# A change to a kernel

A Trainium2 kernel in raw Bass. Each change is traced through the code before it is run; then its result is given, and at the end why.

## The inputs

From the reference program:

~~~python
kernel_name = 'mk_macaron_d2_jaxref_r8_ed6a13'
~~~

The reference program's inputs, by name, type and shape:

~~~text
L0_attn_x: float32 [4, 256, 256]
L0_attn_Wq: float32 [2048, 256]
L0_attn_Wk: float32 [512, 256]
L0_attn_Wv: float32 [512, 256]
L0_attn_Wo: float32 [256, 2048]
L0_ffn_w_gate_up: float32 [2048, 256]
L0_ffn_w_down: float32 [256, 1024]
L1_attn_W_qkv: float32 [768, 256]
L1_attn_W_o: float32 [256, 256]
L1_ffn_gate_w: float32 [8, 256]
L1_ffn_w_gate: float32 [8, 256, 176]
L1_ffn_w_up: float32 [8, 256, 176]
L1_ffn_w_down: float32 [8, 176, 256]
L1_ffn_sw_gate: float32 [256, 704]
L1_ffn_sw_up: float32 [256, 704]
L1_ffn_sw_down: float32 [704, 256]
L1_ffn_shared_gate_w: float32 [256, 1]
~~~

## The kernel

This version passes the check below. Parts that the changes do not touch are left out, as marked.

~~~python
import math
from contextlib import ExitStack
import concourse.bass as bass
from concourse import mybir
P = 128
D = 256
KD = D // P
NB = 4
S = 256
TOK = NB * S
TT = TOK // P
HALF = TOK // 2
TPH = HALF // P
UPH = 2
INTER = 1024
JF = INTER // P
E, I_EXP, I_SH = 8, 176, 704
# ... lines 18 to 34 left out
RU = KV0 + H0
H1, DH1 = 16, 16
# ... lines 37 to 43 stand in the diff
SW = 2.0 ** 10
SH = 2.0 ** 5
SQ = 2.0 ** 4
SP = 2.0 ** 10
A_N, B_N, C_N, D_N = GLU + D, 4 * D, GLU, D
F32, F16, BF16, I32 = mybir.dt.float32, mybir.dt.float16, mybir.dt.bfloat16, mybir.dt.int32
ALU = mybir.AluOpType
ACT = mybir.ActivationFunctionType
AX = mybir.AxisListType
# ... lines 53 to 60 left out
def macaron(nc, x_in, wa_in, wb_in, wc_in, wd_in, wg_in, rope0_in, rope1_in, mask_in, idf_in,
            tri_in, sel_in, out):
    ds = bass.ds
    ctx = ExitStack()
    with ctx:
# ... lines 66 to 69 left out
        WA = sb("WA", [P, A_N * (JF + 1)], F32)
        WB = sb("WB", [P, B_N * (JF + 1)], F32)
# ... lines 72 to 83 left out
        X = sb("X", [P, TT, D], F32)
        XT = sb("XT", [P, 2, KD, TOK], F16)
        XN = sb("XN", [P, NB, 2, ROW], F32)
# ... lines 87 to 100 left out
        ARENA = sb("ARENA", [P, 4736], F32)
# ... lines 102 to 107 left out
        PT1 = ARENA[:, 1152:3456].bitcast(F16).rearrange("p (a s n) -> p a s n", a=6, s=2)
        ROUT = sb("ROUT", [P, 1536], F32)
# ... lines 110 to 137 left out
        MB1 = sb("MB1", [P, 2, 4], BF16)
        R1 = sb("R1", [P, 2, 4], F32)
        VB1 = WA[:, 0:TT * H1 * VC1].bitcast(F16).rearrange("p (s t h n) -> p s t h n", s=2, t=TT, h=H1)
# ... lines 141 to 148 stand in the diff
        XTB = WA[:, 5900:6412].bitcast(F16).rearrange("p (a s k t) -> p a s k t", a=2, s=2, k=KD)
        HTB = WA[0:KH, 6412:6924].bitcast(F16).rearrange("p (a s k t) -> p a s k t", a=2, s=2, k=2)
        YG = [w[:, 6928:8976].rearrange("p (u t k n) -> p u t k n", u=UPH, t=2, k=2) for w in (WA, WB)]
# ... lines 152 to 155 left out
        MASK = sb("MASK", [P, P], BF16)
        IDH = sb("IDH", [P, P], F16)
        IDB = sb("IDB", [P, P], BF16)
# ... lines 159 to 166 left out
        PS = ctx.enter_context(nc.psum_tensor("PS", [P, 8, 512], F32))
# ... lines 168 to 180 left out
        x_sum, bn_half, bn_done = sem("x_sum"), sem("bn_half"), sem("bn_done")
        var_scaled, rstd_done, xn_done = sem("var_scaled"), sem("rstd_done"), sem("xn_done")
        turned, turned_hi, turned_lo = sem("turned"), sem("turned_hi"), sem("turned_lo")
# ... lines 184 to 188 left out
        idx_done, table_done, x_part = sem("idx_done"), sem("table_done"), sem("x_part")
# ... lines 190 to 192 left out
        gathered = [sem(f"gathered{i}") for i in range(NB)]
# ... lines 194 to 206 left out
        qk1_in, v1_in, v1_hi, v1_lo = sem("qk1_in"), sem("v1_in"), sem("v1_hi"), sem("v1_lo")
        rope1_mul, rope1_sum, qk1_hi, qk1_lo = (sem(n) for n in ("rope1_mul", "rope1_sum", "qk1_hi", "qk1_lo"))
        q1_turned, k1_turned, q1_copied, k1_copied = (sem(n) for n in ("q1_turned", "k1_turned", "q1_copied", "k1_copied"))
        scores1, shift1_done, shifted1 = (sem(n) for n in ("scores1", "shift1_done", "shifted1"))
        exp1_done, pt1_hi, pt1_lo = (sem(n) for n in ("exp1_done", "pt1_hi", "pt1_lo"))
        pv1_done, recip1_done, o1_done, proj1_done = (sem(n) for n in ("pv1_done", "recip1_done", "o1_done", "proj1_done"))
        block = ctx.enter_context(nc.Block())
        def after(eng, semaphore, count):
            if not isinstance(count, int) or count > 0:
                eng.wait_ge(semaphore, count)
        TILES = [JF, JF, JS, JS]
        STEPS = [0, 2 * JF, 4 * JF, 4 * JF + 2 * JS, 4 * JF + 4 * JS]
# ... lines 219 to 231 stand in the diff
            hf = u // UPH
            if phase in GLU_OF:
                f = GLU_OF.index(phase)
                eng.wait_ge(down_done, steps_before(f, hf) + TILES[f])
            elif phase == 1:
                eng.wait_ge(proj_done, NS0 * hf + NS0 - 1 + u % UPH)
# ... lines 238 to 242 left out
            return slice(0, P // 2 if last_tile(f, j) else P)
        def weights(f):
# ... lines 245 to 251 stand in the diff
            return SIDE if (n, hf) == (6, 0) else 2 * hf
        def y_tiles(u, phase=None):
# ... lines 254 to 311 left out
        def run_glu(eng, f, hf, step, side, parts=(0, 99)):
# ... lines 313 to 335 left out
        P0, P1 = H0 // 2, H1 // 4
        N_CONST = 3
        def half_of(q, hf):
            return slice(hf * HALF, (hf + 1) * HALF)
# ... lines 340 to 359 stand in the diff
            return QT1B[0][:, pair, :] if pair < 3 else QT1B[1][:, pair - 3, :]
        def even_odd(hf):
            return KZ1[hf].rearrange("p (h e) t -> p h e t", e=2)
# ... lines 363 to 370 left out
        def _(sp):
            x3 = x_in.rearrange("b (t p) d -> p (b t) d", p=P)
            o3 = out.rearrange("b (t p) d -> p (b t) d", p=P)
            sp.dma_start(X[:, 0:TPH, :], x3[:, 0:TPH, :]).then_inc(dma_x[0], 16)
            sp.dma_start(WA[:, A_N:2 * A_N], wa_in[:, 0:A_N]).then_inc(dma_a[0], 16)
            sp.dma_start(WA[:, 2 * A_N:3 * A_N], wa_in[:, A_N:2 * A_N]).then_inc(dma_a[1], 16)
            sp.dma_start(X[:, TPH:, :], x3[:, TPH:, :]).then_inc(dma_x[1], 16)
# ... lines 378 to 380 left out
            for dst, src in ((ROPE0, rope0_in), (ROPE1, rope1_in), (TRI, tri_in)):
                sp.dma_start(dst.ap(), src).then_inc(dma_const, 16)
            sp.dma_start(WB[:, B_N:], wb_in).then_inc(dma_b[0], 16)
            sp.dma_start(WC[:, C_N:], wc_in[:, EXP_TILES * C_N:]).then_inc(dma_c, 16)
            for c, i0, n, e, at in pieces(I_EXP):
                raw = WE[:, (e + 1) * G_N:(e + 2) * G_N].rearrange("p (j n) -> p j n", j=4)
                side = wc_in[:, c * C_N:c * C_N + 2 * D].rearrange("p (j i) -> p j i", j=4)
                sp.dma_start(raw[:, :, at:at + n], side[:, :, i0:i0 + n]).then_inc(dma_g, 16)
            sp.wait_ge(rows_zero, 1)
            sp.wait_ge(base_set, 5)
            for table in XS:
                t3 = table.rearrange("(a p) d -> p a d", p=P)
                sp.dma_start(t3[:, :, 0:D + 1], ROUT[:, 0:D + 1].rearrange("p (o n) -> p o n", o=1)
                             .broadcast_to([P, ROWS // P, D + 1])).then_inc(dma_z, 16)
# ... lines 395 to 424 left out
        def _(pool):
# ... lines 426 to 432 left out
            def turn(n, hf, units=range(UPH)):
                for u in (UPH * hf + i for i in units):
                    c = norm_count(n, u)
                    pool.wait_ge(bn_done, 2 * c + 2)
                    pl.tensor_scalar(RSTD[:, u, 0, :], MV[:, u, :, 1], SX ** -2, EPS * SX ** -2,
                                     ALU.mult, ALU.add).then_inc(var_scaled, 1)
                    pool.wait_ge(var_scaled, c + 1)
                    pl.tensor_tensor(RSTD[:, u, 1, :], RSTD[:, u, 0, :], NHALF[:, :],
                                     ALU.pow).then_inc(rstd_done, 1)
# ... lines 442 to 497 left out
            def rope_sine(r, a):
                pool.wait_ge(rope_swap, 2 * r + 2)
                t2 = T2[:, a, :].rearrange("p (b t) -> p b t", b=2)
                pl.tensor_tensor(t2, t2, ROPE0[:, 1:2, :].broadcast_to([P, 2, S]), ALU.mult).then_inc(rope_sin, 1)
# ... lines 502 to 505 left out
            def step0(hf, p, x):
# ... lines 507 to 515 left out
                pl.tensor_tensor(pr, pr, rs.broadcast_to([P, 2, S]), ALU.mult).then_inc(norm_done, 1)
# ... lines 517 to 531 left out
            def rotated1(t):
                a = t % 2
                pool.wait_ge(rope1_mul, 3 * t + 3)
                pl.tensor_tensor(T1[:, a, :], T1[:, a, :], T2[:, a, :], ALU.add).then_inc(rope1_sum, 1)
            def q1_low(t):
# ... lines 537 to 579 stand in the diff
            pl.memset(ROUT[:, 0:D + 1], 0.0).then_inc(rows_zero, 1)
            pl.iota(IOT[:, :], [[1, 32]], base=0, channel_multiplier=0).then_inc(iota_done, 1)
            pl.iota(IDP[:, :], [[2 * P, ROWS // P + TT]], base=0, channel_multiplier=2).then_inc(iota_done, 1)
# ... lines 583 to 606 left out
            pool.wait_ge(x_sum, 3 * NB + UPH)
# ... lines 608 to 615 left out
        def _(act):
# ... lines 617 to 620 left out
            def split(c, raw, hi, lo, back):
# ... lines 622 to 629 stand in the diff
                                  ACT.Copy).then_inc(turned_hi, 1)
            def routing(n, hf):
                m = ROUTED.index((n, hf))
# ... lines 633 to 676 left out
            def step0(hf, p, x):
                st, r = NS0 * hf + 4 * p + x, RU * hf + KV0 + 2 * p
                more, before = not (isinstance(p, int) and p >= P0 - 1), not (isinstance(p, int) and p in (0, P0))
                if lagged(p, x, 2, P0):
                    act.wait_ge(pt_done, st - 1)
                    after(act, pv_done, st - 3)
                    bank = odd_bank(hf) + 1 if x % 2 else 6
                    sc.activation(PT0[:, x % 2, 0, :], PS[:, bank, :], ACT.Copy, scale=SP).then_inc(pt_hi, 1)
                if lagged(p, x, 0, P0):
                    act.wait_ge(shift_done, st + 1)
                    bank = odd_bank(hf) if x % 2 else 5
# ... lines 688 to 736 left out
            def values1_high(t):
                act.wait_ge(v1_in, t + 1)
                sc.activation(VB1[:, 0, t, :, 0:DH1], PS[:, v_bank(t), 0:D].rearrange("p (h n) -> p h n", n=DH1),
                              ACT.Copy, scale=SQ / (SX * SW)).then_inc(v1_hi, 1)
# ... lines 741 to 750 stand in the diff
                              ACT.Copy).then_inc(qk1_hi, 1)
            def queries1(t):
                act.wait_ge(q1_turned, t + 1)
                q = PS[:, q_bank(t), :].bitcast(F16).rearrange("p (h t) -> p h t", t=P)
                cols = ds(t % TPH * P, P)
                if t < TPH:
                    sc.activation(QT1A[:, :, cols], q, ACT.Copy).then_inc(q1_copied, 1)
                    return
                sc.activation(QT1B[0][:, :, cols], q[:, 0:3, :], ACT.Copy)
# ... lines 760 to 766 stand in the diff
                def tokens_high(b):
                    g = NBK * m + b
                    act.wait_ge(xb_turned, g + 1)
                    after(act, gu_done, g - 1)
# ... lines 771 to 792 left out
                for i in range(NBK + 2):
# ... lines 794 to 800 left out
                        tokens_high(i + 2)
# ... lines 802 to 821 stand in the diff
                    sc.activation(PT1[:, w % 6, 0, :], PS[:, bank, 0:384], ACT.Exp, bias=LNSP[:, :],
                                  scale=SC1 / SQ ** 2).then_inc(pt1_hi, 1)
# ... lines 824 to 846 stand in the diff
            split(*split_a(0))
            turn_high(0, 0)
# ... lines 849 to 876 left out
        def _(dve):
# ... lines 878 to 883 left out
            def part(ins):
                parts[0] += 1
                ins.then_inc(x_part, 1)
                return parts[0]
            def add_shared(m, u):
                y_ready(dve, 3 if m == 0 else 5, u)
                return [part(v.scalar_tensor_tensor(X[:, 2 * u + t, :], y_tiles(u)[:, t, :], SG[:, 2 * u + t:2 * u + t + 1],
                                                    X[:, 2 * u + t, :], ALU.mult, ALU.add)) for t in range(2)]
            def add_expert(u, k, t, done):
                dve.wait_ge(x_part, done)
                return v.scalar_tensor_tensor(X[:, 2 * u + t, :], YG[u // UPH][:, u % UPH, t, k, :],
# ... lines 895 to 902 stand in the diff
                        part(ins)
                ins.then_inc(x_sum, 1)
            def add_phase(phase, u):
# ... lines 906 to 909 left out
                v.scalar_tensor_tensor(X[:, 2 * u:2 * u + 2, :], y_tiles(u, phase), Y_SCALE[phase],
                                       X[:, 2 * u:2 * u + 2, :], ALU.mult, ALU.add).then_inc(x_sum, 1)
            def turn_add(n, u):
                if n:
                    add_phase(n - 1 if n < 5 else 4, u)
            def turn_variance(n, u):
                c, phase = norm_count(n, u), n - 1 if n < 5 else 4
                if n:
                    dve.wait_ge(x_sum, phase * NB + u + 1)
                else:
                    dve.wait_ge(dma_x[u // UPH], 16)
                for t in range(2):
                    v.bn_stats(BST[:, u, t, :], X[:, 2 * u + t, :]).then_inc(bn_half, 1)
                dve.wait_ge(bn_half, 2 * c + 2)
                for t in range(2):
                    v.bn_aggr(MV[:, u, t, :], BST[:, u, t, :]).then_inc(bn_done, 1)
            def turn_stats(n, hf, units=range(UPH)):
                for u in (UPH * hf + i for i in units):
                    turn_add(n, u)
                    turn_variance(n, u)
            def turn_norm(n, hf, units=range(UPH)):
                if n == 4:
                    dve.wait_ge(scattered[hf], 16 * 2 * TPH)
                for u in (UPH * hf + i for i in units):
                    dve.wait_ge(rstd_done, norm_count(n, u) + 1)
# ... lines 935 to 942 stand in the diff
                                    XT[:, 0, :, u * S:(u + 1) * S], ALU.subtract).then_inc(turned_lo, 1)
# ... lines 944 to 955 left out
            def routing_maxima(n, hf):
                l, m = RL[:, :, 0:E], RE[:, 2, :, 0:1]
                at = ROUTED.index((n, hf)) + 1
                if at == 1:
                    dve.wait_ge(dma_z, 64)
                dve.wait_ge(logits, at)
                link(v.tensor_scalar(RL[:, :, 0:GATES], PS[:, route_bank(n, hf), 0:TPH * 16].rearrange("p (t n) -> p t n", t=TPH)
                                     [:, :, 0:GATES], 1 / (SX * SW), None, ALU.mult))
                v.tensor_reduce(m, l, AX.X, ALU.max).then_inc(max_route, 1)
                dve.wait_ge(max_route, at)
# ... lines 966 to 986 left out
            def routing_slots(n, hf):
                at = ROUTED.index((n, hf)) + 1
                dve.wait_ge(prefixed, at)
                count = PS[:, route_bank(n, hf) + 1, 0:(TPH + 1) * E].rearrange("p (t e) -> p t e", e=E)
                ins = v.tensor_tensor(SLB, count[:, 0:TPH, :], K1024[:, :].rearrange("p (o e) -> p o e", o=1)
# ... lines 992 to 1214 left out
            def rotate1(t):
# ... lines 1216 to 1221 left out
                v.tensor_tensor(T1[:, a, :].rearrange("p (h n) -> p h n", n=DH1), ps.rearrange("p (h n) -> p h n", n=DH1),
                                ROPE1[:, t % 2:t % 2 + 1, 0, :].broadcast_to([P, 2 * H1, DH1]),
                                ALU.mult).then_inc(rope1_mul, 1)
                for e in range(2):
                    v.tensor_tensor(t2[:, :, :, e], p2[:, :, :, 1 - e],
                                    sn[:, :, :, e].broadcast_to([P, 2 * H1, DH1 // 2]),
                                    ALU.mult).then_inc(rope1_mul, 1)
            def values1_low(t):
                dve.wait_ge(v1_hi, t + 1)
                v.scalar_tensor_tensor(VB1[:, 1, t, :, 0:DH1],
                                       PS[:, v_bank(t), 0:D].rearrange("p (h n) -> p h n", n=DH1),
                                       SQ / (SX * SW), VB1[:, 0, t, :, 0:DH1], ALU.mult,
# ... lines 1234 to 1318 stand in the diff
            turn_stats(0, 0)
            turn_norm(0, 0)
            split(*split_a(0))
            dve.wait_ge(dma_mask, 16)
            v.tensor_copy(MASK[:, :], T3[:, 0:P]).then_inc(narrowed, 1)
# ... lines 1324 to 1333 left out
            v.tensor_scalar(K128[:, :], KB[:, 0:E], float(P), None, ALU.mult).then_inc(base_set, 1)
            v.tensor_scalar(K1024[:, :], KB[:, 0:E], float(TOK), None, ALU.mult).then_inc(base_set, 1)
# ... lines 1336 to 1364 left out
        def _(pe):
            te = nc.tensor
            def product(dst, left, right, first=True, last=True):
                for n, (a, b) in enumerate(PASSES):
# ... lines 1369 to 1378 stand in the diff
                        for k in range(KD):
                            src = O1S[:, 2 * u + t, k * P:(k + 1) * P] if n == 5 else XN[:, u, t, k * P:(k + 1) * P]
                            ins = te.transpose(PS[:, turn_bank(n, u), k * S + t * P:k * S + (t + 1) * P], src, IDF[:, :])
                    ins.then_inc(turned, 1)
# ... lines 1383 to 1385 left out
            def route_logits(n, hf):
                pe.wait_ge(turned_lo, turn_count(n, UPH * hf + 1) + 1)
# ... lines 1388 to 1395 left out
            def prefix(n, hf):
                at = ROUTED.index((n, hf)) + 1
                pe.wait_ge(sel_done, at)
                out8 = PS[:, route_bank(n, hf) + 1, 0:(TPH + 1) * E]
                mine = MSK[:, TPH * hf:TPH * hf + TPH, :]
                te.matmul(out8[:, 0:TPH * E], LOW[:, :], mine.rearrange("p t e -> p (t e)"), start=True, stop=False,
                          skip_group_check=True)
# ... lines 1403 to 1419 left out
            def glu(f, hf, tail, parts=(0, 99)):
                w, n = weights(f), GLU_TURN[f]
                tok = slice(hf * HALF, (hf + 1) * HALF)
                def step(f, hf, j, a):
                    st = steps_before(f, hf) + j
                    start = isinstance(j, int) and j == 0
                    if start:
                        pe.wait_ge(turned_lo, turn_count(n, UPH * hf + 1) + 1)
                    if (f, hf) == (0, 0):
# ... lines 1429 to 1435 stand in the diff
                        pe.wait_ge(he_done, NBK * (f - 1))
                    after(pe, gated, st if start else st - 1)
# ... lines 1438 to 1458 left out
                def side(f, hf, j):
# ... lines 1460 to 1570 left out
            def attention0(hf, n, th):
# ... lines 1572 to 1603 left out
                for x in range(4):
                    if x == 1:
                        pe.wait_ge(turned_lo, turn_count(n, UPH * th + 1) + 1)
# ... lines 1607 to 1614 left out
            def queries_keys1(t):
                for k in range(KD):
                    ins = product(PS[:, qkv_bank(t), :].rearrange("p (c n) -> p c n", c=2),
                                  lambda s: XT[:, s, k, ds(t * P, P)], lambda s: WD16[:, 3 * k:3 * k + 2, s, :],
                                  k == 0, k == KD - 1)
                ins.then_inc(qk1_in, 1)
            def values1(t):
                for k in range(KD):
                    ins = product(PS[:, v_bank(t), 0:D], lambda s: XT[:, s, k, ds(t * P, P)],
                                  lambda s: WD16[:, 3 * k + 2, s, :], k == 0, k == KD - 1)
                ins.then_inc(v1_in, 1)
# ... lines 1626 to 1686 stand in the diff
                                      lambda s: XT[:, s, k, (2 * u + t) * P:(2 * u + t + 1) * P],
                                      lambda s: WD16[:, 6 + k, s, :], k == 0, k == KD - 1)
                ins.then_inc(proj1_done, 1)
            def attention1():
                pe.wait_ge(ones_set, 2)
                wait_split(pe, W_ALL)
                pe.wait_ge(turned_lo, turn_count(4, 1) + 1)
                for t in range(2):
                    queries_keys1(t)
                    values1(t)
# ... lines 1697 to 1760 stand in the diff
            def left_down(f, hf):
# ... lines 1762 to 1815 left out
    side = lambda n, s: np.concatenate([t["L1_ffn_w_" + n].transpose(1, 0, 2).reshape(D, E * I_EXP), t["L1_ffn_sw_" + s]], axis=1)
# ... lines 1817 to 1842 left out
    for part in range(2):
# ... lines 1844 to 1860 left out
~~~

## The check

Each version is built for the chip and then run in the instruction-level simulator with its race detector on. The run must end, and the outputs must be finite and agree with the reference within bounds. A version can fail by a data race, a semaphore race, a deadlock, NaN or inf, wrong values, a read of memory that it has not written, or a refusal by the build. The simulator fills memory that was never written with NaN and refuses most reads of bytes that still belong to an earlier tile.

## Change 1, to the kernel above

~~~diff
--- before.py
+++ after.py
@@ -37,7 +37,7 @@
 SC1 = DH1 ** -0.5
 VC1 = DH1 + 1
 NG1 = H1
-UN = 2 * H1
+UNITS = 4 * H1
 BLK1 = 3
 EPS = 1e-5
 SX = 2.0 ** 6
@@ -141,8 +141,9 @@
         KZ1 = [KZ1A, WA[:, 4352:8448].bitcast(F16).rearrange("p (h t) -> p h t", t=HALF)]
         QT1B = [WA[:, 8448:9216].bitcast(F16).rearrange("p (h t) -> p h t", t=HALF),
                 ARENA[:, 3456:4736].bitcast(F16).rearrange("p (h t) -> p h t", t=HALF)]
-        QK1 = [x.bitcast(F16).rearrange("p (a h n) -> p a h n", a=2, h=2 * H1)
-               for x in (ARENA[:, 1024:3072], WB[:, 6912:8960])]
+        QK1 = [x.bitcast(F16).rearrange("p (h n) -> p h n", h=2 * H1)
+               for x in (ARENA[:, 1024:2048], ARENA[:, 2048:3072], ARENA[:, 3456:4480], ROUT[:, 0:1024],
+                         WB[:, 6928:7952], WB[:, 7952:8976], WB[:, 6928:7952], WB[:, 7952:8976])]
         O1S = WA[:, 2304:2304 + TT * D].rearrange("p (t n) -> p t n", t=TT)
         XB = WA[:, 4352:4352 + 3 * ROW].rearrange("p (i n) -> p i n", i=3)
         YB = WA[:, 5132:5900].rearrange("p (i n) -> p i n", i=3)
@@ -219,13 +220,14 @@
         GLU_TURN, GLU_OF = [0, 2, 3, 6], [0, 2, 3, 5]
         Y_SCALE = [0.5 / (SH * SW), 1.0 / (SQ * SW), 0.5 / (SH * SW), 0.5 / (SH * SW), 1.0 / (SQ * SW),
                    0.5 / (SH * SW)]
-        TURNS = [(n, h) for n in range(5) for h in range(2)] + [(5, 0), (6, 0), (5, 1), (6, 1)]
+        TURNS = [(n, u) for n in range(5) for u in range(NB)] + [(n, u) for u in range(UPH) for n in (5, 6)] + \
+            [(n, u) for n in (5, 6) for u in range(UPH, NB)]
         NORMS = [t for t in TURNS if t[0] != 5]
         ROUTED = [(3, 0), (3, 1), (6, 0), (6, 1)]
         def turn_count(n, u):
-            return UPH * TURNS.index((n, u // UPH)) + u % UPH
+            return TURNS.index((n, u))
         def norm_count(n, u):
-            return UPH * NORMS.index((n, u // UPH)) + u % UPH
+            return NORMS.index((n, u))
         def steps_before(f, hf):
             return STEPS[f] + hf * TILES[f]
         def y_ready(eng, phase, u):
@@ -245,7 +247,8 @@
             return WA16 if f < 2 else WC16
         SIDE = 6
         def turn_bank(n, u):
-            return SIDE + u % UPH if n == 5 or (n == 6 and u < UPH) or (n == 4 and u >= UPH) else u
+            side = {(4, 2): 7, (4, 3): 7, (5, 0): 7, (6, 0): 7, (5, 1): 6, (6, 1): 6, (5, 2): 7, (5, 3): 6}
+            return side.get((n, u), u)
         def output_bank(u):
             return SIDE + u if u < UPH else u
         def route_bank(n, hf):
@@ -340,20 +343,28 @@
         def odd_bank(hf):
             return 2 * (1 - hf)
         def unit(w):
-            return w // UN, w % UN // 2, w % 2
+            return w // H1, w % H1
+        def scores_bank(w):
+            return w % 2
         def keys_bank(w):
             return 4 + w % 2
-        def value1_bank(g):
-            return 2 + g % 2
+        def value1_bank(w):
+            return 2 + w // 2 % 2
         def qkv_bank(t):
-            return SIDE if t >= TPH else 4 + t % 2
+            return 4 + t if t < 2 else SIDE
         def v_bank(t):
-            return SIDE + 1 if t >= TPH else t % 2
+            return t if t < 2 else (SIDE + 1, SIDE)[t % 2]
         def q_bank(t):
-            return SIDE + 1 if t >= TPH else SIDE
-        K_BANK = SIDE + 1
-        Q_AT, V_AT, TQ_AT, TK_AT = (3, 9, 15, 20), (5, 14, 20, 25), (10, 16, 22, 27), (12, 18, 24, 29)
-        OUT_AT = UN + 5
+            return (SIDE, 4)[t] if t < 2 else (SIDE + 1, SIDE)[t % 2]
+        def k_bank(t):
+            return (SIDE + 1, 5)[t] if t < 2 else SIDE + 1
+        def hosted(w, first, second):
+            b, x = w // H1, w % H1
+            if not 0 <= b < 3 or x not in (first, second):
+                return []
+            return [2 * b + 2 + (x == second)]
+        def shifts(w):
+            return MB1[:, w // 2 % 2, 2 * (w % 2):2 * (w % 2) + 2]
         def queries_of(hf, pair):
             if hf == 0:
                 return QT1A[:, pair, :]
@@ -537,43 +548,36 @@
                 a = t % 2
                 pool.wait_ge(qk1_hi, 2 * t + 1)
                 t4 = T1[:, a, :].rearrange("p (h o n) -> p h o n", o=1, n=DH1)
-                q4 = QK1[t // TPH][:, a, 0:H1, :].rearrange("p h (c s n) -> p h c s n", c=2, s=2)
+                q4 = QK1[t][:, 0:H1, :].rearrange("p h (c s n) -> p h c s n", c=2, s=2)
                 pl.tensor_tensor(q4[:, :, :, 1, :], t4[:, 0:H1].broadcast_to([P, H1, 2, DH1]),
                                  q4[:, :, :, 0, :], ALU.subtract).then_inc(qk1_lo, 1)
             def k1_low(t):
                 a = t % 2
                 pool.wait_ge(qk1_hi, 2 * t + 2)
                 t4 = T1[:, a, :].rearrange("p (h o n) -> p h o n", o=1, n=DH1)
-                k4 = QK1[t // TPH][:, a, H1:, :].rearrange("p h (s c n) -> p h s c n", c=2, s=2)
+                k4 = QK1[t][:, H1:, :].rearrange("p h (s c n) -> p h s c n", c=2, s=2)
                 pl.tensor_tensor(k4[:, :, 1, :, :], t4[:, H1:].broadcast_to([P, H1, 2, DH1]),
                                  k4[:, :, 0, :, :], ALU.subtract).then_inc(qk1_lo, 1)
             def attention1():
                 rotated1(0)
                 rotated1(1)
-                q1_low(0)
-                k1_low(0)
-                q1_low(1)
-                k1_low(1)
-                rotated1(2)
-                rotated1(3)
-                turn(4, 1, (0,))
-                q1_low(2)
-                k1_low(2)
-                turn(4, 1, (1,))
-                q1_low(3)
-                k1_low(3)
-                for w in range(2 * UN):
+                for t in range(2):
+                    q1_low(t)
+                    k1_low(t)
+                for w in range(UNITS):
                     pool.wait_ge(exp1_done, w + 1)
                     pl.tensor_tensor(PT1[:, w % 6, 1, :], PR1[:, w % 3, :], PT1[:, w % 6, 0, :],
                                      ALU.subtract).then_inc(pt1_lo, 1)
-                    if w - 3 in Q_AT:
-                        rotated1(TPH + Q_AT.index(w - 3))
-                    if w - 5 in Q_AT:
-                        q1_low(TPH + Q_AT.index(w - 5))
-                    if w - 6 in Q_AT:
-                        k1_low(TPH + Q_AT.index(w - 6))
-                    if w == OUT_AT + 6:
-                        turn(6, 0)
+                    for t in hosted(w, 2, 7):
+                        rotated1(t)
+                    for t in hosted(w, 5, 9):
+                        q1_low(t)
+                    for t in hosted(w, 6, 10):
+                        k1_low(t)
+                    if w in (8, 24):
+                        turn(4, 1, (w // 16,))
+                    if w in (29, 50):
+                        turn(6, 0, (w // 32,))
             turn(0, 0)
             split(*split_a(0))
             split(*split_a(1))
@@ -622,8 +626,8 @@
                 after(act, w_lo, c - back + 1)
                 after(act, w_lo_pool, c - back + 1)
                 sc.activation(hi, raw, ACT.Copy, scale=SW).then_inc(w_hi, 1)
-            def turn_high(n, hf):
-                for u in range(UPH * hf, UPH * hf + UPH):
+            def turn_high(n, hf, units=range(UPH)):
+                for u in (UPH * hf + i for i in units):
                     act.wait_ge(turned, turn_count(n, u) + 1)
                     sc.activation(XT[:, 0, :, u * S:(u + 1) * S],
                                   PS[:, turn_bank(n, u), :].rearrange("p (k t) -> p k t", k=KD),
@@ -741,10 +745,13 @@
             def qk1_high(t):
                 a = t % 2
                 act.wait_ge(rope1_sum, t + 1)
-                after(act, k1_turned, t - 1)
+                if t >= 6:
+                    act.wait_ge(k1_turned, t - 1)
+                if t in (4, 5):
+                    act.wait_ge(x_sum, 3 * NB + t - 1)
                 t4 = T1[:, a, :].rearrange("p (h o n) -> p h o n", o=1, n=DH1)
-                q4 = QK1[t // TPH][:, a, 0:H1, :].rearrange("p h (c s n) -> p h c s n", c=2, s=2)
-                k4 = QK1[t // TPH][:, a, H1:, :].rearrange("p h (s c n) -> p h s c n", c=2, s=2)
+                q4 = QK1[t][:, 0:H1, :].rearrange("p h (c s n) -> p h c s n", c=2, s=2)
+                k4 = QK1[t][:, H1:, :].rearrange("p h (s c n) -> p h s c n", c=2, s=2)
                 sc.activation(q4[:, :, :, 0, :], t4[:, 0:H1].broadcast_to([P, H1, 2, DH1]),
                               ACT.Copy).then_inc(qk1_hi, 1)
                 sc.activation(k4[:, :, 0, :, :], t4[:, H1:].broadcast_to([P, H1, 2, DH1]),
@@ -760,7 +767,7 @@
                 sc.activation(QT1B[1][:, :, cols], q[:, 3:, :], ACT.Copy).then_inc(q1_copied, 1)
             def keys1(t):
                 act.wait_ge(k1_copied, 2 * t + 1)
-                k = PS[P // 2:, K_BANK, :].bitcast(F16).rearrange("p (h t) -> p h t", t=P)
+                k = PS[P // 2:, k_bank(t), :].bitcast(F16).rearrange("p (h t) -> p h t", t=P)
                 sc.activation(even_odd(t // TPH)[P // 2:, :, 1, ds(t % TPH * P, P)], k,
                               ACT.Copy).then_inc(k1_copied, 1)
             def expert_blocks(m):
@@ -802,20 +809,14 @@
                     if m == 0 and 2 <= i < 18 and i % 2 == 0:
                         split(*split_d(i // 2 - 1))
             def attention1():
-                values1_high(0)
-                values1_high(1)
-                qk1_high(0)
-                qk1_high(1)
-                values1_high(2)
-                values1_high(3)
+                for t in range(2):
+                    values1_high(t)
+                for t in range(2):
+                    qk1_high(t)
                 for t in range(2):
                     queries1(t)
                     keys1(t)
-                    qk1_high(2 + t)
-                for t in range(2, TPH):
-                    queries1(t)
-                    keys1(t)
-                for w in range(2 * UN):
+                for w in range(UNITS):
                     bank = keys_bank(w)
                     act.wait_ge(shifted1, w + 1)
                     after(act, pv1_done, w - 5)
@@ -824,23 +825,20 @@
                     after(act, pt1_lo, w - 2)
                     sc.activation(PR1[:, w % 3, :], PS[:, bank, 0:384], ACT.Exp, bias=LNSP[:, :],
                                   scale=SC1 / SQ ** 2).then_inc(exp1_done, 1)
-                    if w in V_AT:
-                        values1_high(TPH + V_AT.index(w))
-                    if w - 4 in Q_AT:
-                        qk1_high(TPH + Q_AT.index(w - 4))
-                    if w in TQ_AT:
-                        queries1(TPH + TQ_AT.index(w))
-                    if w in TK_AT:
-                        keys1(TPH + TK_AT.index(w))
-                    if w == 1:
-                        turn_high(4, 1)
-                    if w == OUT_AT + 1:
-                        turn_high(5, 0)
-                    if w == OUT_AT + 11:
-                        turn_high(6, 0)
-                    if w == OUT_AT + 16:
+                    for t in hosted(w, 2, 13):
+                        values1_high(t)
+                    for t in hosted(w, 3, 8):
+                        qk1_high(t)
+                    for t in hosted(w, 7, 11):
+                        queries1(t)
+                    for t in hosted(w, 9, 12):
+                        keys1(t)
+                    for at, n, u in ((15, 4, 2), (21, 5, 0), (31, 4, 3), (36, 6, 0), (40, 5, 1), (53, 6, 1), (55, 5, 2)):
+                        if w == at:
+                            turn_high(n, u // UPH, (u % UPH,))
+                    if w == 59:
                         routing(6, 0)
-                turn_high(5, 1)
+                turn_high(5, 1, (1,))
             act.wait_ge(zeroed, 5)
             sc.activation(LNSP2[:, :], LNSP[:, :], ACT.Tanh).then_inc(table, 1)
             act.wait_ge(dma_a[0], 16)
@@ -895,8 +893,11 @@
                                               WK[:, k, 2 * u + t:2 * u + t + 1], X[:, 2 * u + t, :], ALU.mult, ALU.add)
             def combine(m, u):
                 done = add_shared(m, u) if u >= UPH else [parts[0]] * 2
+                combine_second(u, combine_first(m, u, done))
+            def combine_first(m, u, done):
                 dve.wait_ge(gathered[u], 16 * (m + 1))
-                done = [part(add_expert(u, 0, t, done[t])) for t in range(2)]
+                return [part(add_expert(u, 0, t, done[t])) for t in range(2)]
+            def combine_second(u, done):
                 for t in range(2):
                     ins = add_expert(u, 1, t, done[t])
                     if t == 0:
@@ -935,8 +936,8 @@
                     for t in range(2):
                         v.tensor_scalar(XN[:, u, t, 0:D], X[:, 2 * u + t, :], MV[:, u, t, 0:1],
                                         RSTD[:, u, 1, t:t + 1], ALU.subtract, ALU.mult).then_inc(xn_done, 1)
-            def turn_low(n, hf):
-                for u in range(UPH * hf, UPH * hf + UPH):
+            def turn_low(n, hf, units=range(UPH)):
+                for u in (UPH * hf + i for i in units):
                     dve.wait_ge(turned_hi, turn_count(n, u) + 1)
                     v.tensor_tensor(XT[:, 1, :, u * S:(u + 1) * S],
                                     PS[:, turn_bank(n, u), :].rearrange("p (k t) -> p k t", k=KD),
@@ -1234,85 +1235,75 @@
                                        ALU.subtract).then_inc(v1_lo, 1)
             def keys1(t):
                 dve.wait_ge(k1_turned, t + 1)
-                k = PS[0:P // 2, K_BANK, :].bitcast(F16).rearrange("p (h t) -> p h t", t=P)
+                k = PS[0:P // 2, k_bank(t), :].bitcast(F16).rearrange("p (h t) -> p h t", t=P)
                 v.tensor_copy(even_odd(t // TPH)[0:P // 2, :, 0, ds(t % TPH * P, P)], k).then_inc(k1_copied, 1)
             def maxima(w):
-                hf, g, i = unit(w)
                 dve.wait_ge(scores1, w + 1)
                 for qt, cols in ((0, slice(0, P)), (1, slice(P, 3 * P))):
-                    v.tensor_reduce(MB1[:, g % 2, 2 * qt + i:2 * qt + i + 1], PS[:, i, cols], AX.X, ALU.max,
+                    v.tensor_reduce(shifts(w)[:, qt:qt + 1], PS[:, scores_bank(w), cols], AX.X, ALU.max,
                                     negate=True).then_inc(shift1_done, 1)
             def normalise(n):
-                hf, g = n // NG1, n % NG1
-                o = PS[:, value1_bank(g), 0:128].rearrange("p (t n) -> p t n", t=4)
-                r1 = R1[:, g % 2, :].rearrange("p (t n) -> p t n", n=1)
+                b, g = unit(2 * n)
+                o = PS[:, value1_bank(2 * n), 0:128].rearrange("p (h t n) -> p h t n", h=2, t=2)
+                r1 = R1[:, n % 2, :].rearrange("p (h t n) -> p h t n", h=2, n=1)
                 dve.wait_ge(pv1_done, 2 * n + 2)
-                v.reciprocal(r1, o[:, :, DH1:VC1]).then_inc(recip1_done, 1)
+                v.reciprocal(r1, o[:, :, :, DH1:VC1]).then_inc(recip1_done, 1)
                 dve.wait_ge(recip1_done, n + 1)
-                v.tensor_tensor(O1S[:, TPH * hf:TPH * hf + 4, ds(g * DH1, DH1)], o[:, :, 0:DH1],
-                                r1.broadcast_to([P, 4, DH1]), ALU.mult).then_inc(o1_done, 1)
+                v.tensor_tensor(O1S[:, 2 * b:2 * b + 2, ds(g * DH1, 2 * DH1)].rearrange("p t (h n) -> p h t n", h=2),
+                                o[:, :, :, 0:DH1], r1.broadcast_to([P, 2, 2, DH1]), ALU.mult).then_inc(o1_done, 1)
             def attention1():
                 rotate1(0)
                 rotate1(1)
                 values1_low(0)
                 values1_low(1)
-                turn_stats(4, 1, (0,))
+                shared = [add_shared(0, u) for u in range(UPH, NB)]
                 dve.wait_ge(kz_zero, 12)
-                rotate1(2)
-                values1_low(2)
                 keys1(0)
-                rotate1(3)
-                values1_low(3)
                 keys1(1)
-                turn_stats(4, 1, (1,))
-                turn_norm(4, 1, (0,))
-                keys1(2)
-                turn_norm(4, 1, (1,))
-                keys1(3)
                 maxima(0)
                 maxima(1)
-                for w in range(2 * UN):
-                    if w + 2 < 2 * UN:
+                done = {}
+                for w in range(UNITS):
+                    if w + 2 < UNITS:
                         maxima(w + 2)
                     if w >= 5 and w % 2:
                         normalise((w - 5) // 2)
-                    if w - 1 in Q_AT:
-                        rotate1(TPH + Q_AT.index(w - 1))
-                    if w - 1 in V_AT:
-                        values1_low(TPH + V_AT.index(w - 1))
-                    if w in TK_AT:
-                        keys1(TPH + TK_AT.index(w))
-                    if w == 1:
-                        turn_low(4, 1)
-                    if w == OUT_AT + 1:
-                        turn_low(5, 0)
-                    if w == OUT_AT + 4:
-                        turn_stats(6, 0, (0,))
-                    if w == OUT_AT + 5:
-                        turn_add(6, 1)
-                    if w == OUT_AT + 6:
-                        turn_variance(6, 1)
-                    if w == OUT_AT + 7:
-                        turn_norm(6, 0, (0,))
-                    if w == OUT_AT + 8:
-                        turn_norm(6, 0, (1,))
-                    if w == OUT_AT + 11:
-                        turn_low(6, 0)
-                    if w == OUT_AT + 14:
+                    for t in hosted(w, 1, 5):
+                        rotate1(t)
+                    for t in hosted(w, 3, 14):
+                        values1_low(t)
+                    for t in hosted(w, 9, 12):
+                        keys1(t)
+                    if w in (2, 18):
+                        done[w] = combine_first(0, 2 + w // 16, shared[w // 16])
+                    if w in (4, 20):
+                        combine_second(2 + w // 16, done[w - 2])
+                    if w in (7, 23):
+                        turn_variance(4, 2 + w // 16)
+                    if w in (10, 26):
+                        turn_norm(4, 1, (w // 16,))
+                    for at, n, u in ((15, 4, 2), (21, 5, 0), (31, 4, 3), (36, 6, 0), (40, 5, 1), (53, 6, 1), (55, 5, 2)):
+                        if w == at:
+                            turn_low(n, u // UPH, (u % UPH,))
+                    if w in (27, 48):
+                        turn_add(6, w // 32)
+                    if w in (28, 49):
+                        turn_variance(6, w // 32)
+                    if w in (30, 51):
+                        turn_norm(6, 0, (w // 32,))
+                    if w == 57:
                         routing_maxima(6, 0)
-                    if w == OUT_AT + 15:
+                    if w == 58:
                         routing_ties(6, 0)
-                    if w == OUT_AT + 16:
+                    if w == 59:
                         routing_above(6, 0)
-                    if w == OUT_AT + 17:
+                    if w == 60:
                         routing_selected(6, 0)
-                    if w == OUT_AT + 20:
-                        routing_slots(6, 0)
-                    if w == OUT_AT + 22:
-                        routing_weights(6, 0)
-                normalise(2 * NG1 - 2)
-                normalise(2 * NG1 - 1)
-                turn_low(5, 1)
+                normalise(UNITS // 2 - 2)
+                normalise(UNITS // 2 - 1)
+                routing_slots(6, 0)
+                turn_low(5, 1, (1,))
+                routing_weights(6, 0)
             dve.wait_ge(dma_id, 16)
             v.tensor_copy(IDH[:, :], IDF[:, :]).then_inc(narrowed, 1)
             v.tensor_copy(IDB[:, :], IDF[:, :]).then_inc(narrowed, 1)
@@ -1369,10 +1360,10 @@
                     ins = te.matmul(dst, left(a), right(b), start=first and n == 0, stop=last and n == 2,
                                     skip_group_check=True)
                 return ins
-            def turn(n, hf):
-                for u in range(UPH * hf, UPH * hf + UPH):
+            def turn(n, hf, units=range(UPH)):
+                for u in (UPH * hf + i for i in units):
                     if n == 5:
-                        pe.wait_ge(o1_done, NG1 * (hf + 1))
+                        pe.wait_ge(o1_done, H1 // 2 * (u + 1))
                     else:
                         pe.wait_ge(xn_done, 2 * norm_count(n, u) + 2)
                     for t in range(2):
@@ -1429,7 +1420,7 @@
                         wait_split(pe, j + 1)
                     if (f, hf) == (2, 0) and j == 0:
                         wait_split(pe, READY_C)
-                    if f >= 2 and start and (n, hf) in ROUTED:
+                    if f >= 2 and j == (1 if (n, hf) == (6, 0) else 0) and (n, hf) in ROUTED:
                         pe.wait_ge(idx_done, ROUTED.index((n, hf)) + 1)
                     if f >= 2 and hf == 1 and j == PRE[f]:
                         pe.wait_ge(ye_copied, NBK * (f - 1))
@@ -1626,61 +1617,64 @@
             def turn_q(t):
                 pe.wait_ge(qk1_lo, 2 * t + 1)
                 for x in range(H1 // 2):
-                    src = QK1[t // TPH][:, t % 2, :, :].rearrange("p h n -> p (h n)")[:, x * P:(x + 1) * P]
+                    src = QK1[t].rearrange("p h n -> p (h n)")[:, x * P:(x + 1) * P]
                     ins = te.transpose(PS[:, q_bank(t), :].bitcast(F16)[:, x * P:(x + 1) * P], src, IDH[:, :])
                 ins.then_inc(q1_turned, 1)
             def turn_k(t):
                 pe.wait_ge(qk1_lo, 2 * t + 2)
                 for x in range(H1 // 2):
                     y = x + H1 // 2
-                    src = QK1[t // TPH][:, t % 2, :, :].rearrange("p h n -> p (h n)")[:, y * P:(y + 1) * P]
-                    ins = te.transpose(PS[:, K_BANK, :].bitcast(F16)[:, x * P:(x + 1) * P], src, IDH[:, :])
+                    src = QK1[t].rearrange("p h n -> p (h n)")[:, y * P:(y + 1) * P]
+                    ins = te.transpose(PS[:, k_bank(t), :].bitcast(F16)[:, x * P:(x + 1) * P], src, IDH[:, :])
                 ins.then_inc(k1_turned, 1)
             def diagonal(bank):
                 return PS[:, bank, 0:BLK1 * P].rearrange("p (b n) -> p b n", b=BLK1)[:, 0:BLK1:2, :]
             def twice(x):
                 return x.rearrange("p (o n) -> p o n", o=1).broadcast_to([P, 2, P])
             def scores_of(w):
-                hf, g, i = unit(w)
+                b, g = unit(w)
+                hf, at, bank = b // 2, b % 2 * S, scores_bank(w)
+                if g == 0:
+                    pe.wait_ge(q1_copied, 2 * b + 2)
+                    pe.wait_ge(k1_copied, 4 * b + 4)
                 after(pe, shift1_done, 2 * (w - 2) + 2)
                 for qt, c0 in ((0, 0), (1, P)):
-                    te.matmul(PS[:, i, c0:c0 + (qt + 1) * P], queries_of(hf, g // 2)[:, i * S + qt * P:i * S + (qt + 1) * P],
-                              KZ1[hf][:, g, i * S:i * S + (qt + 1) * P], start=qt == 0, stop=False,
-                              skip_group_check=True)
-                te.matmul(diagonal(i), IDB[:, :], twice(MASK[:, :]), start=False, stop=True,
+                    te.matmul(PS[:, bank, c0:c0 + (qt + 1) * P], queries_of(hf, g // 2)[:, at + qt * P:at + (qt + 1) * P],
+                              KZ1[hf][:, g, at:at + (qt + 1) * P], start=qt == 0, stop=False, skip_group_check=True)
+                te.matmul(diagonal(bank), IDB[:, :], twice(MASK[:, :]), start=False, stop=True,
                           skip_group_check=True).then_inc(scores1, 1)
             def turned_scores(w):
-                hf, g, i = unit(w)
-                bank = keys_bank(w)
+                b, g = unit(w)
+                hf, at, bank = b // 2, b % 2 * S, keys_bank(w)
                 after(pe, exp1_done, w - 1)
                 for kt in range(2):
-                    te.matmul(PS[:, bank, 2 * kt * P:2 * P + kt * P], KZ1[hf][:, g, i * S + kt * P:i * S + (kt + 1) * P],
-                              queries_of(hf, g // 2)[:, i * S + kt * P:(i + 1) * S], start=kt == 0, stop=False,
+                    te.matmul(PS[:, bank, 2 * kt * P:2 * P + kt * P], KZ1[hf][:, g, at + kt * P:at + (kt + 1) * P],
+                              queries_of(hf, g // 2)[:, at + kt * P:at + S], start=kt == 0, stop=False,
                               skip_group_check=True)
                 te.matmul(diagonal(bank), MASK[:, :], twice(IDB[:, :]), start=False, stop=False, skip_group_check=True)
             def shift(w):
-                hf, g, i = unit(w)
                 bank = keys_bank(w)
                 pe.wait_ge(shift1_done, 2 * w + 2)
                 for qt in range(2):
-                    ins = te.matmul(PS[:, bank, qt * P:(1 + 2 * qt) * P],
-                                    MB1[:, g % 2, 2 * qt + i:2 * qt + i + 1].broadcast_to([P, P]),
+                    ins = te.matmul(PS[:, bank, qt * P:(1 + 2 * qt) * P], shifts(w)[:, qt:qt + 1].broadcast_to([P, P]),
                                     twice(IDB[:, :]) if qt else IDB[:, :], start=False, stop=qt == 1,
                                     skip_group_check=True)
                 ins.then_inc(shifted1, 1)
             def values_of(w):
-                hf, g, i = unit(w)
+                b, g = unit(w)
+                if g == 0:
+                    pe.wait_ge(v1_lo, 2 * b + 2)
                 pe.wait_ge(pt1_lo, w + 1)
                 after(pe, o1_done, w // 2 - 1)
                 for qt in range(2):
                     for kt in range(qt + 1):
                         blk = qt + kt
-                        c0 = (2 * i + qt) * 32
-                        ins = product(PS[:, value1_bank(g), c0:c0 + VC1], lambda s: PT1[:, w % 6, s, blk * P:(blk + 1) * P],
-                                      lambda s: VB1[:, s, TPH * hf + 2 * i + kt, g, :], kt == 0, kt == qt)
+                        c0 = (2 * (w % 2) + qt) * 32
+                        ins = product(PS[:, value1_bank(w), c0:c0 + VC1], lambda s: PT1[:, w % 6, s, blk * P:(blk + 1) * P],
+                                      lambda s: VB1[:, s, 2 * b + kt, g, :], kt == 0, kt == qt)
                 ins.then_inc(pv1_done, 1)
             def output(u):
-                pe.wait_ge(turned_lo, turn_count(5, UPH * (u // UPH) + 1) + 1)
+                pe.wait_ge(turned_lo, turn_count(5, u) + 1)
                 for t in range(2):
                     for k in range(KD):
                         ins = product(y_tiles(u, 4)[:, t, :],
@@ -1697,64 +1691,71 @@
                 last_down(2, 1)
                 for t in range(2):
                     pe.wait_ge(rope1_mul, 3 * t + 3)
-                    queries_keys1(2 + t)
-                    pe.wait_ge(v1_lo, t + 1)
-                    values1(2 + t)
-                for t in range(TPH):
-                    after(pe, q1_copied, t)
                     turn_q(t)
-                    after(pe, k1_copied, 2 * t)
                     turn_k(t)
-                pe.wait_ge(v1_lo, TPH)
-                pe.wait_ge(rope1_mul, 3 * TPH)
-                pe.wait_ge(q1_copied, TPH)
-                pe.wait_ge(k1_copied, 2 * TPH)
+                pe.wait_ge(v1_lo, 2)
                 scores_of(0)
                 scores_of(1)
-                for w in range(2 * UN):
+                for w in range(UNITS):
                     turned_scores(w)
                     shift(w)
-                    if w == UN - 2:
-                        pe.wait_ge(q1_copied, TT)
-                        pe.wait_ge(k1_copied, 2 * TT)
-                    if w + 2 < 2 * UN:
+                    if w + 2 < UNITS:
                         scores_of(w + 2)
+                    if w == 3:
+                        pe.wait_ge(x_part, 2 * UPH + 2 * 3 + 2 * UPH)
                     if w >= 3:
                         values_of(w - 3)
-                    if w == 0:
-                        turn(4, 1)
-                    if w in Q_AT:
-                        t = TPH + Q_AT.index(w)
-                        pe.wait_ge(turned_lo, turn_count(4, 3) + 1)
+                    for t in hosted(w, 0, 4):
+                        pe.wait_ge(turned_lo, turn_count(4, t // 2) + 1)
+                        pe.wait_ge(q1_copied, t - t % 2)
+                        pe.wait_ge(v1_lo, t - t % 2)
                         pe.wait_ge(rope1_mul, 3 * t)
                         queries_keys1(t)
-                    if w in V_AT:
-                        t = TPH + V_AT.index(w)
+                    for t in hosted(w, 1, 13):
                         pe.wait_ge(k1_copied, 2 * t)
+                        pe.wait_ge(q1_copied, t + t % 2)
                         values1(t)
-                    if w in TQ_AT:
-                        t = TPH + TQ_AT.index(w)
-                        pe.wait_ge(v1_lo, t + 1)
+                    for t in hosted(w, 7, 11):
+                        pe.wait_ge(rope1_mul, 3 * t + 3)
+                        pe.wait_ge(v1_lo, t + 1 - t % 2)
+                        turn_q(t)
+                    for t in hosted(w, 9, 12):
+                        pe.wait_ge(q1_copied, t + 1 - t % 2)
                         pe.wait_ge(k1_copied, 2 * t)
-                        turn_q(t)
-                    if w in TK_AT:
-                        t = TPH + TK_AT.index(w)
-                        pe.wait_ge(q1_copied, t + 1)
                         turn_k(t)
-                    if w == OUT_AT:
-                        turn(5, 0)
-                    if w in (OUT_AT + 3, OUT_AT + 4):
-                        output(w - OUT_AT - 3)
-                    if w == OUT_AT + 10:
-                        turn(6, 0)
-                    if w == OUT_AT + 13:
+                    if w == 14:
+                        pe.wait_ge(k1_copied, 8)
+                        turn(4, 1, (0,))
+                    if w == 20:
+                        pe.wait_ge(v1_lo, 5)
+                        turn(5, 0, (0,))
+                    if w == 24:
+                        pe.wait_ge(rope1_mul, 18)
+                        output(0)
+                    if w == 30:
+                        pe.wait_ge(k1_copied, 12)
+                        turn(4, 1, (1,))
+                    if w == 35:
+                        pe.wait_ge(v1_lo, 7)
+                        turn(6, 0, (0,))
+                    if w == 39:
+                        pe.wait_ge(rope1_mul, 24)
+                        turn(5, 0, (1,))
+                    if w == 46:
+                        pe.wait_ge(k1_copied, 16)
+                        output(1)
+                    if w == 52:
+                        pe.wait_ge(v1_lo, 8)
+                        turn(6, 0, (1,))
+                    if w == 54:
+                        turn(5, 1, (0,))
+                    if w == 56:
                         route_logits(6, 0)
-                    if w == OUT_AT + 19:
+                    if w == UNITS - 1:
                         prefix(6, 0)
-                for w in range(2 * UN - 3, 2 * UN):
+                for w in range(UNITS - 3, UNITS):
                     values_of(w)
-                pe.wait_ge(idx_done, 3)
-                turn(5, 1)
+                turn(5, 1, (1,))
                 output(2)
                 output(3)
             nothing = (lambda: None, lambda: None)
~~~

### Trace

1. The hunks in order.
 - `UN` becomes `UNITS = 4 * H1` = 64.
 - `QK1` becomes eight slots: ARENA 1024, 2048 and 3456, ROUT 0, WB 6928 and 7952, the last two used again.
 - `TURNS` is listed per unit, and `turn_count`/`norm_count` are plain indices into it and `NORMS`.
 - `turn_bank` uses banks 6 and 7. Bank helpers are remade, and `hosted` and `shifts` are new.
 - Pool: `attention1` has a new timetable.
 - ACT: `turn_high` takes units, `qk1_high` has new waits, the timetable is new.
 - DVE: `combine` is split in two, `turn_low` takes units, maxima/normalise/timetable are remade.
 - PE: `turn` takes units, the `idx_done` wait moves for (6,0), and q/k turns, scores, values, output and timetable are remade.

2. QK1 slots. Slots 0 and 1 lie in ARENA 1024:3072 and overlap PT1 at 1152:3456. The first write of PT1 follows `shifted1` 1, which PE issues after `scores_of(0)` with `pe.wait_ge(q1_copied, 2 * b + 2)` = 2 and `k1_copied` 4. Both slots are then read out. Slot 2 overlaps `QT1B[1]`, first written by `queries1(4)`, whose `q1_turned` 5 comes after the transposes of t=2. Slots 4 and 5 are the `YG[1]` halves for units 2 and 3. `qk1_high(4)` waits for `x_sum` 12+3 = 15 and `qk1_high(5)` for 16, exactly the ends of those combines. Slots 6 and 7 repeat 4 and 5 and wait for `k1_turned` 5 and 6. Earlier uses of ROUT are in omitted lines.

3. Could the y banks be overwritten before `add_shared` reads them? The new PE wait at w=3 is `x_part` >= 4 + 6 + 4 = 14. Parts: shared for units 0,1 give 4, their combines give 3 each (6), shared for units 2,3 give 4. The total is 14, met before `keys1(0)` on DVE. Part 15 comes from the same strict-FIFO engine (the Trainium skill's queue description), so it does not stand in for part 14. The count agrees.

4. Side banks for block b=0, PE order.
 - w=0: qkv(2) in bank 6.
 - w=1: v(2) in bank 7, after `k1_copied` 4 and `q1_copied` 2.
 - w=4: qkv(3) in bank 6 after `rope1_mul` 9.
 - w=7: q(2) in bank 7 after `v1_lo` 3.
 - w=9: k(2) in bank 7 after `q1_copied` 3.
 - w=11: q(3) in bank 6 after `rope1_mul` 12.
 - w=12: k(3) in bank 7 after `q1_copied` 3 and `k1_copied` 6.
 - w=13: v(3) in bank 6 after `q1_copied` 4.
 - w=14: turn(4,2) in bank 7 after `k1_copied` 8.
 Each bank's previous reader is waited for. Scores in banks 0 and 1 follow `v1_lo` 2, and turned scores in banks 4 and 5 follow the t=1 copies.

5. Normalisation order. `NORMS` indices are (4,2)=18, (4,3)=19, (6,0)=20, (6,1)=21. DVE issues `turn_variance(4,2)` at w=7, `(4,3)` at w=23, `(6,0)` at w=28, `(6,1)` at w=49. Pool turns follow at 8, 24, 29, 50. The order on both engines equals the list, so `bn_done` and `rstd_done` counts hold.

6. Turn order: does the same hold for `TURNS`? The list is `[(n, u) for n in range(5) for u in range(NB)]`, twenty entries, then (5,0), (6,0), (5,1), (6,1), (5,2), (5,3), (6,2), (6,3). So (4,0)=16, (4,1)=17, (4,2)=18, (4,3)=19, (5,0)=20. PE issues turns inside `attention1` at w=14 (4,2), w=20 (5,0), w=30 (4,3), w=35 (6,0), w=39 (5,1), w=52, w=54, then the tail. Thus (5,0) is issued before (4,3), against the list.

7. Values of `turned`. PE adds one per unit by `ins.then_inc(turned, 1)`. On entry it is 18, matching `pe.wait_ge(turned_lo, turn_count(4, 1) + 1)` = 18. After w=14 it is 19, and ACT's `turn_high(4, 1, (0,))` at w=15 waits for 18+1 = 19, which passes. After w=20 it is 20. Can turn(5,0) itself be reached? It waits for `o1_done` 8: `normalise(7)` runs at DVE w=19 on `pv1_done` 16, given by `values_of(15)` at PE w=18. It can.

8. At w=21 ACT does the exp, then the tuple `(21, 5, 0)` calls `turn_high(5, 0, (0,))`, which does `act.wait_ge(turned, turn_count(n, u) + 1)` = 21. The value is 20. DVE at w=21 calls `turn_low(5, 0, (0,))`, waiting for `turned_hi` 21, which stands at 19.

9. Can PE still reach w=30, where `turn(4, 1, (1,))` would bring `turned` to 21? ACT has finished exp for w=0..21, so `exp1_done` = 22. PE needs `exp1_done` w-1 in `turned_scores(w)`: w=23 needs 22 and passes. DVE in trip 21 issued `maxima(23)` before stopping, so `shift1_done` is 48. `shift(23)` needs 48 and passes. `scores_of(24)` needs 2*22+2 = 46 and passes. At w=23 `values_of(20)` needs `pt1_lo` 21, which Pool can supply, and `o1_done` 9, covered by `normalise(8)` at DVE w=21. The hosted work at w=23 is `turn_q(4)`; it waits for `rope1_mul` 15 and `v1_lo` 5, both produced by DVE by w=19. At w=24 `turned_scores(24)` needs `exp1_done` 23, which ACT never produces, since exp 22 is behind the wait. The later `output(0)` also asks `turned_lo` for 21. No other printed line adds to `turned` meanwhile.

10. Pool cannot break the cycle: at w=22 it waits for `exp1_done` 23. Its `turn(4,1,(1,))` at w=24 adds nothing to `turned` in any case. ACT and DVE wait on a turn behind PE's w=24, and PE waits on ACT.

11. Remaining places. The `idx_done` wait for (6,0) moves to j=1 and `routing_weights` to the tail; neither is reached. XT overwrites for unit 0 by turn (5,0) follow the reads of tokens 0 and 1. Nothing printed fails before w=21. The inverted count is independent of timing, so the forecast is that the run stops there, with ACT, DVE, PE and Pool all waiting.

Verdict before the run: it deadlocks (chance of passing: 3 in 100).

### Result

The version deadlocked.

~~~text
DeadlockException: Deadlock detected!
simulate(): machine quiescent with 46 timeline(s) still parked — deadlock:
  core 0 I-12139: parked on SemWait { wait: SyncWait { sync_type: semaphore, id: 223, ant_name: Some("exp1_done"), wait_mode: sem_ge_imm, wait_value: Some(23), wait_reg: None }, receive_overhead_ns: 29 }
  core 0 I-1818: parked on SemWait { wait: SyncWait { sync_type: semaphore, id: 223, ant_name: Some("exp1_done"), wait_mode: sem_ge_imm, wait_value: Some(23), wait_reg: None }, receive_overhead_ns: 35 }
[cut]
~~~

## Trying a fix

Steps 6 to 9 found it: `exp1_done` 23 in the message is PE's `turned_scores(24)` and Pool's w=22, while ACT waits for `turned` 21 at 20. `TURNS` must follow issue order. Bank reuse at w=23 and w=27 also lacks waits for the side banks' readers.

~~~diff
--- before.py
+++ after.py
@@ -221,6 +221,6 @@
         Y_SCALE = [0.5 / (SH * SW), 1.0 / (SQ * SW), 0.5 / (SH * SW), 0.5 / (SH * SW), 1.0 / (SQ * SW),
                    0.5 / (SH * SW)]
-        TURNS = [(n, u) for n in range(5) for u in range(NB)] + [(n, u) for u in range(UPH) for n in (5, 6)] + \
-            [(n, u) for n in (5, 6) for u in range(UPH, NB)]
+        TURNS = [(n, u) for n in range(5) for u in range(NB)][:-1] + \
+            [(5, 0), (4, 3), (6, 0), (5, 1), (6, 1), (5, 2), (5, 3), (6, 2), (6, 3)]
         NORMS = [t for t in TURNS if t[0] != 5]
         ROUTED = [(3, 0), (3, 1), (6, 0), (6, 1)]
@@ -1719,4 +1719,8 @@
                         pe.wait_ge(rope1_mul, 3 * t + 3)
                         pe.wait_ge(v1_lo, t + 1 - t % 2)
+                        if t == 4:
+                            pe.wait_ge(turned_lo, turn_count(5, 0) + 1)
+                        if t == 5:
+                            pe.wait_ge(x_sum, 4 * NB + 1)
                         turn_q(t)
                     for t in hosted(w, 9, 12):
~~~

The list now gives (5,0) count 20 and (4,3) count 21, as PE issues them; `NORMS` is unchanged. `turn_q(4)` waits for the copy of turn (5,0) out of bank 7, `turn_q(5)` for `turn_add(6, 0)` out of bank 6. Both come from DVE trips whose needs PE has already issued, so no new cycle appears. The remaining risk is a reuse of ROUT, T1 or a routing bank in left-out lines. Chance of passing: 72 in 100.

The patched version passed the check.

The run confirms that the counts now follow PE's issue order and that the two added waits bring no deadlock; the version was not run on a chip. The reordered list cures the deadlock. No run tested either wait alone. That `output(0)` fills bank 6 rests on the left-out body of `y_tiles`. `turn_q(6)` and `turn_q(7)` are covered through `maxima(39)` and `maxima(43)`.

## Why change 1 failed

The rule comes from the code: an index used as a semaphore target must equal the order in which the incrementing engine, here PE for `turned`, issues its increments. Before the change `TURNS` went by half, and PE issued `turn(4, 1)` at w=0 and `turn(5, 0)` at `OUT_AT` = 37, so list and order agreed. A chip would hang too, since the wait can never be met; the Trainium skill's page on debugging hangs names unsatisfiable semaphore waits as a cause.

The second fault, found by reading and not shown by a run, has its own rule: a write to a PSUM bank must be ordered after every read by another engine of its old contents in the quadrants it writes. `turn_q(4)` waits for `rope1_mul` 15 and `v1_lo` 5, and `shift(23)` for `maxima(23)`; DVE issues all of these before `turn_low(5, 0, (0,))`. `turn_q(5)` likewise has nothing ordered after `turn_add(6, 0)`. Before the change the last hosted turn stood at w=29, ahead of `OUT_AT`.

The trace in hindsight. The forecast was right. Steps 6 to 8 decided it and hold: the list order against PE's issue order, then a count one short of the wait. Step 9 leaves out waits that also pass, `qk1_lo` 9 in `turn_q(4)` and `shift1_done` 48 for `scores_of(25)`. Step 4 follows the side banks for block 0 only, so the reuse of bank 7 by `turn_q(4)` and of bank 6 by `turn_q(5)` was missed; the patched version has a wait for each. Step 2 leaves earlier uses of ROUT to omitted lines; the passing run reports no fault there.

To carry over. When a semaphore target is the index of an item in an order list, write out the trips at which the incrementing engine issues each item and compare that sequence with the list entry by entry. When work is moved between trips, repeat the bank table for every block, not only the first, and include the turns and outputs that share those banks.
